# A change to a kernel

A Trainium2 kernel in raw Bass. Each change is traced through the code before it is run; then its result is given, and at the end why.

## The kernel

This version passes the check below.

~~~python
from contextlib import ExitStack
import concourse.bass as bass
from concourse import mybir
F32 = mybir.dt.float32
BF16 = mybir.dt.bfloat16
F16 = mybir.dt.float16
I32 = mybir.dt.int32
ALU = mybir.AluOpType
ACT = mybir.ActivationFunctionType
AX = mybir.AxisListType
P = 128
B = 1024
T = B // P
S = 16
D = 16
Q = S * D
F = 39
K = 16
H = D
R = 8
GF = P // (2 * R)
G = -(-F // GF)
W = GF * R
HI = 2 * GF
HP = H // 2
N1, N2 = 512, 256
M1, M2 = N1 // P, N2 // P
DC = 16
EPAD = Q + 2 * R
GA = 3
FIELDS_A = 10
LP = 125
LMAX = 10
T2 = T // 2
HB = T2 * P
def window_grid():
    width = S * K
    grid = []
    for g in range(G):
        fields = range(g * GF, min((g + 1) * GF, F))
        bounds = [(max(0, (width * i + width - 1) // F - R + 1), width * i // F) for i in fields]
        fits = [(q0, step) for q0 in range(bounds[0][0], bounds[0][1] + 1) for step in (6, 7)
                if all(lo <= q0 + 13 * (n // 2) + step * (n % 2) <= hi for n, (lo, hi) in enumerate(bounds))]
        grid.append(fits[0])
    return grid
GRID = window_grid()
assert GRID[GA][0] >= FIELDS_A * D - R and GRID[GA - 1][0] + 13 * 3 + 7 + R <= FIELDS_A * D
def small_tables(rows):
    return [(f, n // LP) for f, n in enumerate(rows) if n % LP == 0 and n <= LP * LMAX]
def tower(nc, ids, small_ids, tables, tab_small, x0, w_top1_z, w_top1_d, w_top2, dense_t, params, meets, pick, identity,
          small, out):
    NS = len(small)
    AT = [sum(j for f, j in small[:n]) for n in range(NS + 1)]
    SLOTS = AT[NS]
    large = [f for f in range(S) if f not in [f for f, j in small]]
    large_a = [f for f in large if f < FIELDS_A]
    large_b = [f for f in large if f >= FIELDS_A]
    NA = len([f for f, j in small if f < FIELDS_A])
    late = [[], list(range(NA, NA + 1)), list(range(NA + 1, NS))]
    oh_at = [2 * AT[n] for n in range(NA + 1)]
    for n in range(NA + 1, NS):
        oh_at.append(AT[n] - AT[NA + 1])
    assert AT[NS] - AT[NA + 1] <= 2 * AT[1]
    OH_SLOTS = 2 * AT[NA] + small[NA][1]
    with ExitStack() as ctx:
        def sb(name, shape, dt=F32):
            return ctx.enter_context(nc.sbuf_tensor(name, shape, dt))
        def psum(name, shape, dt=F32):
            return ctx.enter_context(nc.psum_tensor(name, shape, dt))
        def sem(name):
            return ctx.enter_context(nc.semaphore(name))
        ids_sb = sb("ids_sb", [P, T, S], I32)
        ident = sb("ident", [P, P])
        meets_sb = sb("meets_sb", [P, G, D, W], BF16)
        params_sb = sb("params_sb", [P, G * K + 2 * H + 2 + M1 + 2 * M2 + K + 2 + SLOTS])
        alpha_sb = params_sb[:, 0:G * K].rearrange("p (g k) -> p g k", k=K)
        w_sb = params_sb[:, G * K:G * K + 2 * H].rearrange("p (q h) -> p q h", h=H)
        hv_sb = params_sb[:, G * K + 2 * H:G * K + 2 * H + 2]
        b1_sb = params_sb[:, G * K + 2 * H + 2:][:, 0:M1]
        b2_sb = params_sb[:, G * K + 2 * H + 2 + M1:][:, 0:M2]
        w3_sb = params_sb[:, G * K + 2 * H + 2 + M1 + M2:][:, 0:M2]
        same_k = params_sb[:, G * K + 2 * H + 2 + M1 + 2 * M2:][:, 0:K]
        of_h = params_sb[:, G * K + 2 * H + 2 + M1 + 2 * M2 + K:][:, 0:2]
        slot_row = params_sb[:, G * K + 2 * H + 2 + M1 + 2 * M2 + K + 2:]
        alpha_pad = sb("alpha_pad", [P, G, 3, 2 * P - K], BF16)
        alpha3 = alpha_pad[:, :, :, P - K:P]
        alpha_r = sb("alpha_r", [P, G, K])
        zeros = sb("zeros", [P, 4 * P], BF16)
        wbd = sb("wbd", [P, 2, H, K])
        a1t_sb = sb("a1t_sb", [P, 2, 2, P])
        coef = sb("coef", [P, G, HP, 2, K])
        w1_sb = sb("w1_sb", [P, 2, N1])
        w1d_sb = sb("w1d_sb", [DC, N1])
        w2_sb = sb("w2_sb", [P, M1, N2])
        dense_sb = sb("dense_sb", [DC, B])
        tab3 = sb("tab3", [LP, SLOTS, 3, D], BF16)
        ids_rows = sb("ids_rows", [NS, B], I32)
        ids_rows16 = sb("ids_rows16", [P, B], F16)
        pick_sb = sb("pick_sb", [P, NS], F16)
        ids_bc = sb("ids_bc", [LP, NS, B], F16)
        onehot = sb("onehot", [LP, OH_SLOTS, HB], BF16)
        x_rep = sb("x_rep", [P, 2, G, HP, P])
        tab_sb, tab_r = [x_rep[0:LP, 1, g].rearrange("p c b -> p (c b)")[:, 0:SLOTS * D]
                         .rearrange("p (j d) -> p j d", d=D) for g in range(2)]
        e_sb = sb("e_sb", [P, T, EPAD])
        e_both = sb("e_both", [P, 2, G, R, 2, GF])
        x_sb = sb("x_sb", [P, G, HP, P])
        z_sb = sb("z_sb", [P, 2, 2, P])
        h1_sb = sb("h1_sb", [P, M1, P])
        h2_sb = sb("h2_sb", [P, M2, P])
        y_sb = sb("y_sb", [P, T])
        ea = [psum(f"ea{i}", [P, 4, P]) for i in range(2)]
        eb = [psum(f"eb{i}", [P, 4, P]) for i in range(2)]
        hp1 = [psum(f"hp1_{i}", [P, 4, P]) for i in range(2)]
        zp = psum("zp", [P, 4, P])
        hp2 = psum("hp2", [P, 4, P])
        h2_ps, y_ps = hp2[:, 0:M2, :], hp2[:, M2, 0:1]
        s_ids = sem("s_ids")
        s_ident = sem("s_ident")
        s_params = sem("s_params")
        s_meets = [sem(f"s_meets_{i}") for i in range(3)]
        s_small_ids = sem("s_small_ids")
        rows_zero = sem("rows_zero")
        rows_cast = sem("rows_cast")
        bc_done = sem("bc_done")
        s_tab = sem("s_tab")
        s_w1 = sem("s_w1")
        s_w2 = sem("s_w2")
        s_xa = [sem("s_xa_0"), sem("s_xa_1")]
        s_xb = [sem("s_xb_0"), sem("s_xb_1")]
        s_ea = [sem("s_ea_0"), sem("s_ea_1")]
        s_eb = [sem("s_eb_0"), sem("s_eb_1")]
        e_pad = sem("e_pad")
        ids_cast = sem("ids_cast")
        tab_step = sem("tab_step")
        tab_ready = sem("tab_ready")
        oh_ready = sem("oh_ready")
        oh_done = sem("oh_done")
        oh_taken = sem("oh_taken")
        split_step = sem("split_step")
        alpha_split = sem("alpha_split")
        wbd_ready = sem("wbd_ready")
        zeros_ready = sem("zeros_ready")
        pad_ready = sem("pad_ready")
        a1t_done = sem("a1t_done")
        a1t_copied = sem("a1t_copied")
        coef_done = sem("coef_done")
        coef_ready = sem("coef_ready")
        wina_ready = sem("wina_ready")
        winb_ready = sem("winb_ready")
        eta_done = sem("eta_done")
        etb_done = sem("etb_done")
        x_ready = sem("x_ready")
        z_done = sem("z_done")
        z_ready = sem("z_ready")
        h1_done = sem("h1_done")
        h1_ready = sem("h1_ready")
        h2_done = sem("h2_done")
        h2_ready = sem("h2_ready")
        y_done = sem("y_done")
        y_ready = sem("y_ready")
        s_out = sem("s_out")
        def flat(bank):
            return bank.rearrange("p a b -> p (a b)")
        def a1t_bank(g):
            return [zp, hp2][g % 2][:, 0:2, 0:W]
        def coef_bank(g):
            return flat([ea[0], ea[1], ea[0], ea[1], hp1[1]][g][:, 0:2, :])
        def bc_bank(n, half):
            return [ea, eb, hp1][min(n, 2)][half]
        def batch_part(n, late_part):
            return slice(0, T) if n < NA else slice(T2, T) if late_part else slice(0, T2)
        def oh_of(n, late_part, j):
            if n < NA:
                at = oh_at[n] + 2 * (j - AT[n])
                return onehot[:, at:at + 2, :].rearrange("p a b -> p (a b)")
            return onehot[:, oh_at[n] + j - AT[n], :]
        def oh_bank(n, late_part):
            chunks = batch_part(n, late_part)
            bank = hp1[n % 2] if late_part else eb[n % 2]
            return flat(bank[:])[:, 0:(chunks.stop - chunks.start) * 3 * D].rearrange("p (t s d) -> p t s d", s=3, d=D)
        def lookup_at(n, late_part):
            return NS + n - NA if late_part else n
        block = ctx.enter_context(nc.Block())
        @block.sync
        def _(sp):
            sp.dma_start(ids_sb[:], ids.rearrange("(p t) f -> p t f", t=T)).then_inc(s_ids, 16)
            def load_meets(n, gs):
                sp.dma_start(meets_sb[:, gs], meets[:, gs]).then_inc(s_meets[n], 16)
            sp.dma_start(ids_rows[:], small_ids).then_inc(s_small_ids, 16)
            sp.dma_start(pick_sb[:], pick).then_inc(s_small_ids, 16)
            sp.dma_start(params_sb[:], params).then_inc(s_params, 16)
            load_meets(0, slice(0, 1))
            sp.dma_start(tab_sb, tab_small).then_inc(s_tab, 16)
            load_meets(1, slice(1, 3))
            load_meets(2, slice(3, G))
            sp.dma_start(ident[:], identity).then_inc(s_ident, 16)
            def load_x0(t, slot, gs, landed):
                src = x0[bass.ds(t, 1), gs.start:gs.stop].rearrange("t g q n -> q (t g) n")
                for place in range(R):
                    sp.dma_start(x_rep[HI * place:HI * (place + 1), slot, gs.start:gs.stop, :, :]
                                 .rearrange("q g c b -> q g (c b)"), src).then_inc(landed, 16)
            load_x0(0, 0, range(GA), s_xa[0])
            load_x0(0, 0, range(GA, G), s_xb[0])
            sp.dma_start(w1_sb[:], w_top1_z.rearrange("(q p) n -> p q n", p=P)).then_inc(s_w1, 16)
            sp.dma_start(w1d_sb[:], w_top1_d).then_inc(s_w1, 16)
            sp.dma_start(dense_sb[:], dense_t).then_inc(s_w1, 16)
            sp.dma_start(w2_sb[:], w_top2.rearrange("(m p) n -> p m n", p=P)).then_inc(s_w2, 16)
            sp.wait_ge(tab_ready, 1)
            load_x0(1, 1, range(GA), s_xa[1])
            load_x0(1, 1, range(GA, G), s_xb[1])
            with sp.Fori(1, T // 2) as i:
                for slot in range(2):
                    sp.wait_ge(x_ready, (2 * i + slot - 2) * G + GA)
                    load_x0(2 * i + slot, slot, range(GA), s_xa[slot])
                    sp.wait_ge(x_ready, (2 * i + slot - 1) * G)
                    load_x0(2 * i + slot, slot, range(GA, G), s_xb[slot])
            sp.wait_ge(y_ready, T)
            sp.dma_start(out.rearrange("(p t) o -> p (t o)", t=T), y_sb[:]).then_inc(s_out, 16)
            sp.wait_ge(s_out, 16)
        @block.gpsimd
        def _(pool):
            nc.gpsimd.memset(e_sb[:, :, Q:], 0.0).then_inc(e_pad, 1)
            pool.wait_ge(s_ids, 16)
            for t in range(T):
                for s_e, fields in ((s_ea, large_a), (s_eb, large_b)):
                    if t >= 2:
                        pool.wait_ge(s_e[t % 2], 16 * len(fields) * (t // 2))
                    for f in fields:
                        pool.indirect_dma_start(e_sb[:, t, f * D:(f + 1) * D], None, tables[f],
                                                bass.IndirectOffsetOnAxis(ids_sb[:, t, f:f + 1], 0))\
                            .then_inc(s_e[t % 2], 16)
        @block.tensor
        def _(pe):
            def keep_warm(n):
                for _ in range(n):
                    nc.tensor.matmul(flat(hp1[0][:]), zeros[:, 0:P], zeros[:], start=True, stop=True)
            def spread_ids(n):
                if n >= 3:
                    pe.wait_ge(ids_cast, n)
                for half in range(2):
                    last = nc.tensor.matmul(flat(bc_bank(n, half)[0:LP]), pick_sb[:, n:n + 1].broadcast_to([P, LP]),
                                            ids_rows16[:, half * HB:(half + 1) * HB], start=True, stop=True)
                last.then_inc(bc_done, 1)
            def look_up(n, late_part):
                pe.wait_ge(oh_ready, lookup_at(n, late_part) + 1)
                if not late_part and n >= 2:
                    pe.wait_ge(oh_taken, n - 1)
                chunks = batch_part(n, late_part)
                for c in range(chunks.stop - chunks.start):
                    for j in range(AT[n], AT[n + 1]):
                        last = nc.tensor.matmul(oh_bank(n, late_part)[:, c, :, :],
                                                oh_of(n, late_part, j)[:, c * P:(c + 1) * P],
                                                tab3[:, j, :, :], start=(j == AT[n]), stop=(j == AT[n + 1] - 1))
                last.then_inc(oh_done, 1)
            def a1t(g):
                if g in (0, 1, 3):
                    pe.wait_ge(s_meets[(g + 1) // 2], 16)
                if g >= 2:
                    pe.wait_ge(a1t_copied, g - 1)
                for dh in range(2):
                    for d in range(D // 2):
                        for part in range(3):
                            first = dh == 0 and d == 0 and part == 0
                            last = nc.tensor.matmul(
                                a1t_bank(g)[:, dh, :], alpha_pad[:, g, part, P - K - K * d:2 * P - K - K * d],
                                meets_sb[:, g, dh * D // 2 + d, :], start=first,
                                stop=(d == D // 2 - 1 and part == 2), skip_group_check=True)
                last.then_inc(a1t_done, 1)
            def coefficients(g):
                pe.wait_ge(a1t_copied, g + 1)
                if g == 0:
                    pe.wait_ge(ids_cast, 1)
                if g in (2, 3):
                    pe.wait_ge(coef_ready, g - 1)
                if g == 4:
                    pe.wait_ge(ids_cast, NS)
                for dh in range(2):
                    last = nc.tensor.matmul(coef_bank(g), a1t_sb[:, g % 2, dh, :], wbd[:, dh, :, :],
                                            start=(dh == 0), stop=(dh == 1))
                last.then_inc(coef_done, 1)
            pe.wait_ge(zeros_ready, 1)
            keep_warm(7)
            pe.wait_ge(rows_cast, 1)
            pe.wait_ge(s_small_ids, 32)
            for n in range(3):
                spread_ids(n)
            pe.wait_ge(alpha_split, 1)
            a1t(0)
            a1t(1)
            pe.wait_ge(wbd_ready, 1)
            coefficients(0)
            a1t(2)
            spread_ids(3)
            pe.wait_ge(tab_ready, 1)
            look_up(0, False)
            coefficients(1)
            spread_ids(4)
            coefficients(2)
            look_up(1, False)
            spread_ids(5)
            a1t(3)
            look_up(2, False)
            a1t(4)
            look_up(3, False)
            def windows_a(t, slot):
                pe.wait_ge(wina_ready, t + 1)
                for g in range(GA):
                    last = nc.tensor.transpose(ea[slot][:, g, :],
                                               e_both[:, slot, g].rearrange("p r h i -> p (r h i)"), ident[:])
                last.then_inc(eta_done, 1)
            def windows_b(t, slot):
                pe.wait_ge(winb_ready, t + 1)
                for g in range(GA, G):
                    last = nc.tensor.transpose(eb[slot][:, g - GA, :],
                                               e_both[:, slot, g].rearrange("p r h i -> p (r h i)"), ident[:])
                last.then_inc(etb_done, 1)
            def z_sum(t, slot, g):
                pe.wait_ge(x_ready, t * G + g + 1)
                for pair in range(HP):
                    zh, c = pair // 4, pair % 4
                    last = nc.tensor.matmul(zp[32 * c:32 * c + 32, zh, :],
                                            coef[:, g, pair, :, :].rearrange("p h k -> p (h k)"),
                                            x_sb[:, g, pair, :],
                                            start=(g == 0 and zh == 0), stop=(g == G - 1), skip_group_check=True)
                last.then_inc(z_done, 1)
            def layer1(t, slot):
                for m in range(M1):
                    nc.tensor.matmul(hp1[m // 2][:, m % 2, :], w1d_sb[:, m * P:(m + 1) * P],
                                     dense_sb[:, bass.ds(t * P, P)], start=(m % 2 == 0), stop=False,
                                     skip_group_check=True)
                pe.wait_ge(z_ready, t + 1)
                for half in range(2):
                    for m in range(M1 // 2):
                        cols = slice((2 * half + m) * P, (2 * half + m + 1) * P)
                        for k in range(2):
                            last = nc.tensor.matmul(hp1[half][:, m, :], w1_sb[:, k, cols], z_sb[:, slot, k, :],
                                                    start=False, stop=(k == 1), skip_group_check=True)
                    last.then_inc(h1_done, 1)
            def layer2(t):
                for k in range(M1):
                    pe.wait_ge(h1_ready, M1 * t + k + 1)
                    for m in range(M2):
                        last = nc.tensor.matmul(h2_ps[:, m, :], w2_sb[:, k, m * P:(m + 1) * P], h1_sb[:, k, :],
                                                start=(k == 0 and m == 0), stop=(k == M1 - 1), skip_group_check=True)
                last.then_inc(h2_done, 1)
            def layer3(t):
                pe.wait_ge(h2_ready, t + 1)
                for k in range(M2):
                    last = nc.tensor.matmul(y_ps, h2_sb[:, k, :], w3_sb[:, k:k + 1],
                                            start=(k == 0), stop=(k == M2 - 1))
                last.then_inc(y_done, 1)
            def chunk(t, slot, first=False, last=False):
                if not first:
                    if isinstance(t, int) and t < len(late):
                        pe.wait_ge(oh_taken, NS + sum(len(n) for n in late[:t]))
                    layer1(t - 1, 1 - slot)
                if first:
                    coefficients(3)
                    coefficients(4)
                    look_up(4, False)
                    keep_warm(6)
                    look_up(5, False)
                    keep_warm(6)
                    pe.wait_ge(coef_ready, G)
                    z_sum(t, slot, 0)
                    pe.wait_ge(oh_taken, NS)
                    windows_b(t, slot)
                else:
                    windows_b(t, slot)
                    z_sum(t, slot, 0)
                z_sum(t, slot, 1)
                if not first:
                    layer2(t - 1)
                z_sum(t, slot, 2)
                if not last:
                    windows_a(t + 1, 1 - slot)
                z_sum(t, slot, 3)
                if isinstance(t, int) and t < len(late):
                    for n in late[t]:
                        look_up(n, True)
                if not first:
                    layer3(t - 1)
                z_sum(t, slot, 4)
            pe.wait_ge(s_ident, 16)
            pe.wait_ge(coef_ready, 3)
            windows_a(0, 0)
            chunk(0, 0, first=True)
            pe.wait_ge(s_w1, 48)
            pe.wait_ge(s_w2, 16)
            chunk(1, 1)
            chunk(2, 0)
            pe.wait_ge(oh_taken, 2 * NS - NA)
            with pe.Fori(0, 2) as i:
                chunk(2 * i + 3, 1)
                chunk(2 * i + 4, 0)
            chunk(T - 1, 1, last=True)
            layer1(T - 1, 1)
            layer2(T - 1)
            layer3(T - 1)
        @block.vector
        def _(dve):
            steps = [0]
            def step(ins):
                steps[0] += 1
                ins.then_inc(split_step, 1)
                dve.wait_ge(split_step, steps[0])
            def make_onehots(n, late_part, js=None):
                dve.wait_ge(ids_cast, n + 1)
                if late_part:
                    dve.wait_ge(oh_done, n + 1)
                elif n > NA:
                    dve.wait_ge(oh_done, 1)
                chunks = batch_part(n, late_part)
                for j in js or range(AT[n], AT[n + 1]):
                    last = nc.vector.tensor_scalar(oh_of(n, late_part, j), ids_bc[:, n, chunks.start * P:chunks.stop * P],
                                                   slot_row[0:LP, j:j + 1], None, ALU.is_equal)
                    if j == AT[n + 1] - 1:
                        last.then_inc(oh_ready, 1)
            def take_rows(n, late_part):
                dve.wait_ge(oh_done, lookup_at(n, late_part) + 1)
                f = small[n][0]
                nc.vector.tensor_reduce(e_sb[:, batch_part(n, late_part), f * D:(f + 1) * D],
                                        oh_bank(n, late_part).rearrange("p t s d -> p t d s"),
                                        AX.X, ALU.add).then_inc(oh_taken, 1)
            nc.vector.memset(zeros[:], 0.0).then_inc(zeros_ready, 1)
            nc.vector.memset(ids_rows16[:], 0.0).then_inc(rows_zero, 1)
            nc.vector.memset(alpha_pad[:], 0.0).then_inc(pad_ready, 1)
            dve.wait_ge(s_small_ids, 32)
            dve.wait_ge(rows_zero, 1)
            nc.vector.tensor_copy(ids_rows16[0:NS], ids_rows[:]).then_inc(rows_cast, 1)
            dve.wait_ge(pad_ready, 1)
            dve.wait_ge(s_params, 16)
            step(nc.vector.tensor_copy(alpha3[:, :, 0, :], alpha_sb))
            step(nc.vector.tensor_tensor(alpha_r[:], alpha_sb, alpha3[:, :, 0, :], ALU.subtract))
            step(nc.vector.tensor_copy(alpha3[:, :, 1, :], alpha_r[:]))
            nc.vector.tensor_tensor(alpha3[:, :, 2, :], alpha_r[:], alpha3[:, :, 1, :], ALU.subtract)\
              .then_inc(alpha_split, 1)
            for dh in range(2):
                last = nc.vector.scalar_tensor_tensor(
                    out=wbd[:, dh, :, :], in0=w_sb[:, dh, :].unsqueeze(2).broadcast_to([P, H, K]),
                    scalar=hv_sb[:, dh:dh + 1], in1=same_k.unsqueeze(1).broadcast_to([P, H, K]),
                    op0=ALU.mult, op1=ALU.mult)
            last.then_inc(wbd_ready, 1)
            make_onehots(0, False, range(AT[0], AT[1] // 2))
            dve.wait_ge(tab_step, 1)
            nc.vector.tensor_tensor(tab_r, tab_sb, tab3[:, :, 0, :], ALU.subtract).then_inc(tab_step, 1)
            make_onehots(0, False, range(AT[1] // 2, AT[1]))
            dve.wait_ge(tab_step, 3)
            nc.vector.tensor_tensor(tab3[:, :, 2, :], tab_r, tab3[:, :, 1, :], ALU.subtract).then_inc(tab_ready, 1)
            make_onehots(1, False)
            make_onehots(2, False)
            take_rows(0, False)
            take_rows(1, False)
            make_onehots(3, False)
            take_rows(2, False)
            make_onehots(4, False)
            make_onehots(5, False)
            take_rows(3, False)
            take_rows(4, False)
            def products(t, slot, uses, g):
                if g == 0:
                    dve.wait_ge(s_xa[slot], 16 * R * (uses + 1))
                    dve.wait_ge(eta_done, t + 1)
                if g == GA:
                    dve.wait_ge(s_xb[slot], 16 * R * (uses + 1))
                    dve.wait_ge(etb_done, t + 1)
                if not (isinstance(t, int) and t == 0):
                    dve.wait_ge(z_done, (t - 1) * G + g + 1)
                window = ea[slot][:, g, :] if g < GA else eb[slot][:, g - GA, :]
                nc.vector.tensor_tensor(x_sb[:, g, :, :], x_rep[:, slot, g, :, :],
                                        window.unsqueeze(1).broadcast_to([P, HP, P]), ALU.mult).then_inc(x_ready, 1)
            NL = 2 * G - 1
            slots = [(n, j) for n in range(NA, NS) for j in range(AT[n], AT[n + 1])]
            late_slots = [slots[len(slots) * max(0, i - G) // NL:len(slots) * max(0, min(i + 1 - G, NL)) // NL]
                          for i in range(3 * G)]
            for t in range(3):
                for g in range(G):
                    products(t, t % 2, t // 2, g)
                    if t == 0 and g == 0:
                        take_rows(5, False)
                    if g == G - 1:
                        for n in late[t]:
                            take_rows(n, True)
                    for n, j in late_slots[G * t + g]:
                        make_onehots(n, True, [j])
            with dve.Fori(0, 2) as i:
                for g in range(G):
                    products(2 * i + 3, 1, i + 1, g)
                for g in range(G):
                    products(2 * i + 4, 0, i + 2, g)
            for g in range(G):
                products(T - 1, 1, T // 2 - 1, g)
        @block.scalar
        def _(act):
            def cast_ids(n):
                act.wait_ge(bc_done, n + 1)
                for half in range(2):
                    last = nc.scalar.copy(ids_bc[:, n, half * HB:(half + 1) * HB], flat(bc_bank(n, half)[0:LP]))
                last.then_inc(ids_cast, 1)
            def copy_a1t(g):
                act.wait_ge(a1t_done, g + 1)
                if g >= 2:
                    act.wait_ge(coef_done, g - 1)
                for dh in range(2):
                    last = nc.scalar.copy(
                        a1t_sb[:, g % 2, dh, :].rearrange("p (r h i) -> p r h i", h=2, i=GF),
                        a1t_bank(g)[:, dh, :].rearrange("p (r i) -> p r i", i=GF).unsqueeze(2).broadcast_to([P, R, 2, GF]))
                last.then_inc(a1t_copied, 1)
            def copy_coefficients(g):
                act.wait_ge(coef_done, g + 1)
                found = coef_bank(g).rearrange("p (c h k) -> p c h k", h=2, k=K)
                for h in range(2):
                    last = nc.scalar.activation(coef[:, g, :, h, :], found[:, :, h, :], ACT.Copy,
                                                scale=of_h[:, h:h + 1])
                last.then_inc(coef_ready, 1)
            def take_windows(t, slot, gs):
                for g in gs:
                    q0, stp = GRID[g]
                    base = e_sb[:, bass.ds(t, 1), q0:q0 + R]
                    src = bass.AP(tensor=base.tensor, offset=base.offset,
                                  ap=[base.ap[0], [1, R], [0, 2], [13, GF // 2], [stp, 2]])
                    last = nc.scalar.copy(e_both[:, slot, g].rearrange("p r h (j m) -> p r h j m", m=2), src)
                return last
            def windows_a(t, slot, uses):
                act.wait_ge(s_ea[slot], 16 * len(large_a) * (uses + 1))
                if not (isinstance(t, int) and t < 2):
                    act.wait_ge(eta_done, t - 1)
                take_windows(t, slot, range(GA)).then_inc(wina_ready, 1)
            def windows_b(t, slot, uses):
                act.wait_ge(s_eb[slot], 16 * len(large_b) * (uses + 1))
                if not (isinstance(t, int) and t < 2):
                    act.wait_ge(etb_done, t - 1)
                take_windows(t, slot, range(GA, G)).then_inc(winb_ready, 1)
            def copy_z(t, slot):
                act.wait_ge(z_done, (t + 1) * G)
                nc.scalar.copy(z_sb[:, slot, :, :], zp[:, 0:2, :]).then_inc(z_ready, 1)
            def relu1(t):
                for m in range(M1):
                    act.wait_ge(h1_done, 2 * t + 1 + m // 2)
                    nc.scalar.activation(h1_sb[:, m, :], hp1[m // 2][:, m % 2, :], ACT.Relu,
                                         bias=b1_sb[:, m:m + 1]).then_inc(h1_ready, 1)
            def relu2(t):
                act.wait_ge(h2_done, t + 1)
                for m in range(M2):
                    last = nc.scalar.activation(h2_sb[:, m, :], h2_ps[:, m, :], ACT.Relu, bias=b2_sb[:, m:m + 1])
                last.then_inc(h2_ready, 1)
            def copy_y(t):
                act.wait_ge(y_done, t + 1)
                nc.scalar.copy(y_sb[:, bass.ds(t, 1)], y_ps).then_inc(y_ready, 1)
            def chunk(t, slot, uses, first=False, last=False):
                windows_b(t, slot, uses)
                if not first:
                    relu1(t - 1)
                if not last:
                    windows_a(t + 1, 1 - slot, uses + slot)
                if not first:
                    relu2(t - 1)
                    copy_y(t - 1)
                copy_z(t, slot)
            cast_ids(0)
            act.wait_ge(s_tab, 16)
            nc.scalar.copy(tab3[:, :, 0, :], tab_sb).then_inc(tab_step, 1)
            cast_ids(1)
            act.wait_ge(s_params, 16)
            copy_a1t(0)
            cast_ids(2)
            act.wait_ge(tab_step, 2)
            nc.scalar.copy(tab3[:, :, 1, :], tab_r).then_inc(tab_step, 1)
            copy_a1t(1)
            copy_coefficients(0)
            copy_a1t(2)
            cast_ids(3)
            copy_coefficients(1)
            copy_coefficients(2)
            cast_ids(4)
            cast_ids(5)
            copy_a1t(3)
            copy_a1t(4)
            act.wait_ge(e_pad, 1)
            act.wait_ge(oh_taken, NA)
            windows_a(0, 0, 0)
            copy_coefficients(3)
            copy_coefficients(4)
            act.wait_ge(oh_taken, NS)
            chunk(0, 0, 0, first=True)
            chunk(1, 1, 0)
            chunk(2, 0, 1)
            with act.Fori(0, 2) as i:
                chunk(2 * i + 3, 1, i + 1)
                act.wait_ge(oh_taken, 2 * NS - NA)
                chunk(2 * i + 4, 0, i + 2)
            chunk(T - 1, 1, T // 2 - 1, last=True)
            relu1(T - 1)
            relu2(T - 1)
            copy_y(T - 1)
def kernel(**inputs):
    import numpy as np
    import ml_dtypes
    import concourse.bacc as bacc
    from concourse.bass_utils import run_bass_kernel_spmd as run
    nc = bacc.Bacc("TRN2", target_bir_lowering=False, num_devices=1)
    arrays = {}
    def give(name, a):
        a = np.ascontiguousarray(a)
        arrays["in_" + name] = a
        return nc.dram_tensor("in_" + name, a.shape, mybir.dt.from_np(a.dtype), kind="ExternalInput").ap()
    dense = np.asarray(inputs["dense_ctx"])
    w_top1 = np.asarray(inputs["W_top1"])
    ids = give("ids", inputs["ids"])
    tables = [give(f"tbl_{f}", inputs[f"tbl_{f}"]) for f in range(S)]
    x0_rows = np.zeros((B, G * GF, H), np.float32)
    x0_rows[:, 0:F] = np.asarray(inputs["r_x0"])
    x0 = give("r_x0", x0_rows.reshape(P, T, G, GF, HP, 2).transpose(1, 2, 5, 3, 4, 0).reshape(T, G, HI, HP * P))
    w_top1_z = give("w_top1_z", w_top1[0:K * H].reshape(K, H, N1).transpose(1, 0, 2).reshape(K * H, N1))
    w_top1_d = give("w_top1_d", w_top1[K * H:])
    w_top2 = give("w_top2", inputs["W_top2"])
    dense_t = give("dense_t", dense.reshape(P, T, DC).transpose(2, 1, 0).reshape(DC, B))
    alpha_rows = np.zeros((G * P, K), np.float32)
    alpha_rows[0:S * F] = np.asarray(inputs["L0_rec_alpha"])
    params = np.concatenate(
        [alpha_rows.reshape(G, P, K).transpose(1, 0, 2).reshape(P, G * K),
         np.asarray(inputs["L0_rec_w"]).transpose(2, 0, 1).reshape(2, P, H).transpose(1, 0, 2).reshape(P, 2 * H),
         np.asarray(inputs["L0_rec_hv"])[:, :, 0].T.reshape(2, P).T,
         np.asarray(inputs["b_top1"]).reshape(M1, P).T,
         np.asarray(inputs["b_top2"]).reshape(M2, P).T,
         np.asarray(inputs["W_top3"]).reshape(M2, P).T], axis=1)
    small = small_tables([inputs[f"tbl_{f}"].shape[0] for f in range(S)])
    tab_small = give("tab_small", np.concatenate([np.asarray(inputs[f"tbl_{f}"]).reshape(LP, j, D) for f, j in small],
                                                 axis=1))
    ids_small = np.asarray(inputs["ids"])[:, [f for f, j in small]]
    small_ids = give("small_ids", ids_small.reshape(P, T, len(small)).transpose(2, 1, 0).reshape(len(small), B))
    starts = np.array([q0 + 13 * (m // 2) + step * (m % 2) for q0, step in GRID for m in range(GF)])
    n = np.arange(P)[:, None, None, None, None]
    g = np.arange(G)[None, :, None, None, None]
    d = np.arange(D)[None, None, :, None, None]
    i = np.arange(GF)[None, None, None, None, :]
    r = np.arange(R)[None, None, None, :, None]
    field = g * GF + i
    flat = D * (g * P + n) + d
    meet = (n // S == i) & (field < F) & (flat // F == starts[field] + r)
    meets = give("meets", meet.reshape(P, G, D, W).astype(ml_dtypes.bfloat16))
    p = np.arange(P)[:, None]
    of_h = p % HI // GF == np.arange(2)[None, :]
    rows = [p * j + np.arange(j)[None, :] for f, j in small]
    params = give("params", np.concatenate([params, p % K == np.arange(K)[None, :], of_h] + rows, axis=1)
                  .astype(np.float32))
    pick = give("pick", np.eye(P, len(small), dtype=np.float16))
    identity = give("identity", np.eye(P, dtype=np.float32))
    out = nc.dram_tensor("out_y", (B, 1), F32, kind="ExternalOutput").ap()
    tower(nc, ids, small_ids, tables, tab_small, x0, w_top1_z, w_top1_d, w_top2, dense_t, params, meets, pick, identity,
          small, out)
    result = run(nc, [arrays], core_ids=[0])
    return result.results[0]["out_y"]
~~~

## The check

Each version is built for the chip and then run in the instruction-level simulator with its race detector on. The run must end, and the outputs must be finite and agree with the reference within bounds. A version can fail by a data race, a semaphore race, a deadlock, NaN or inf, wrong values, a read of memory that it has not written, or a refusal by the build. The simulator fills memory that was never written with NaN and refuses most reads of bytes that still belong to an earlier tile.

## Change 1, to the kernel above

~~~diff
--- before.py
+++ after.py
@@ -24,7 +24,7 @@
 HI = 2 * GF
 HP = H // 2
 N1, N2 = 512, 256
-M1, M2 = N1 // P, N2 // P
+M1 = N1 // P
 DC = 16
 EPAD = Q + 2 * R
 GA = 3
@@ -47,7 +47,7 @@
 assert GRID[GA][0] >= FIELDS_A * D - R and GRID[GA - 1][0] + 13 * 3 + 7 + R <= FIELDS_A * D
 def small_tables(rows):
     return [(f, n // LP) for f, n in enumerate(rows) if n % LP == 0 and n <= LP * LMAX]
-def tower(nc, ids, small_ids, tables, tab_small, x0, w_top1_z, w_top1_d, w_top2, dense_t, params, meets, pick, identity,
+def tower(nc, ids, small_ids, tables, tab_small, x0, w_top1_z, w_top1_d, w_top2, b_top2, w_top3, dense_t, params, meets, pick, identity,
           small, out):
     NS = len(small)
     AT = [sum(j for f, j in small[:n]) for n in range(NS + 1)]
@@ -72,16 +72,14 @@
         ids_sb = sb("ids_sb", [P, T, S], I32)
         ident = sb("ident", [P, P])
         meets_sb = sb("meets_sb", [P, G, D, W], BF16)
-        params_sb = sb("params_sb", [P, G * K + 2 * H + 2 + M1 + 2 * M2 + K + 2 + SLOTS])
+        params_sb = sb("params_sb", [P, G * K + 2 * H + 2 + M1 + K + 2 + SLOTS])
         alpha_sb = params_sb[:, 0:G * K].rearrange("p (g k) -> p g k", k=K)
         w_sb = params_sb[:, G * K:G * K + 2 * H].rearrange("p (q h) -> p q h", h=H)
         hv_sb = params_sb[:, G * K + 2 * H:G * K + 2 * H + 2]
         b1_sb = params_sb[:, G * K + 2 * H + 2:][:, 0:M1]
-        b2_sb = params_sb[:, G * K + 2 * H + 2 + M1:][:, 0:M2]
-        w3_sb = params_sb[:, G * K + 2 * H + 2 + M1 + M2:][:, 0:M2]
-        same_k = params_sb[:, G * K + 2 * H + 2 + M1 + 2 * M2:][:, 0:K]
-        of_h = params_sb[:, G * K + 2 * H + 2 + M1 + 2 * M2 + K:][:, 0:2]
-        slot_row = params_sb[:, G * K + 2 * H + 2 + M1 + 2 * M2 + K + 2:]
+        same_k = params_sb[:, G * K + 2 * H + 2 + M1:][:, 0:K]
+        of_h = params_sb[:, G * K + 2 * H + 2 + M1 + K:][:, 0:2]
+        slot_row = params_sb[:, G * K + 2 * H + 2 + M1 + K + 2:]
         alpha_pad = sb("alpha_pad", [P, G, 3, 2 * P - K], BF16)
         alpha3 = alpha_pad[:, :, :, P - K:P]
         alpha_r = sb("alpha_r", [P, G, K])
@@ -107,14 +105,16 @@
         x_sb = sb("x_sb", [P, G, HP, P])
         z_sb = sb("z_sb", [P, 2, 2, P])
         h1_sb = sb("h1_sb", [P, M1, P])
-        h2_sb = sb("h2_sb", [P, M2, P])
+        h2_sb = sb("h2_sb", [P, N2])
+        h2w_sb = sb("h2w_sb", [P, N2])
+        b2_sb = sb("b2_sb", [P, N2])
+        w3_sb = sb("w3_sb", [P, N2])
         y_sb = sb("y_sb", [P, T])
         ea = [psum(f"ea{i}", [P, 4, P]) for i in range(2)]
         eb = [psum(f"eb{i}", [P, 4, P]) for i in range(2)]
         hp1 = [psum(f"hp1_{i}", [P, 4, P]) for i in range(2)]
         zp = psum("zp", [P, 4, P])
         hp2 = psum("hp2", [P, 4, P])
-        h2_ps, y_ps = hp2[:, 0:M2, :], hp2[:, M2, 0:1]
         s_ids = sem("s_ids")
         s_ident = sem("s_ident")
         s_params = sem("s_params")
@@ -126,6 +126,7 @@
         s_tab = sem("s_tab")
         s_w1 = sem("s_w1")
         s_w2 = sem("s_w2")
+        s_w3 = sem("s_w3")
         s_xa = [sem("s_xa_0"), sem("s_xa_1")]
         s_xb = [sem("s_xb_0"), sem("s_xb_1")]
         s_ea = [sem("s_ea_0"), sem("s_ea_1")]
@@ -157,7 +158,6 @@
         h1_ready = sem("h1_ready")
         h2_done = sem("h2_done")
         h2_ready = sem("h2_ready")
-        y_done = sem("y_done")
         y_ready = sem("y_ready")
         s_out = sem("s_out")
         def flat(bank):
@@ -206,6 +206,8 @@
             sp.dma_start(w1d_sb[:], w_top1_d).then_inc(s_w1, 16)
             sp.dma_start(dense_sb[:], dense_t).then_inc(s_w1, 16)
             sp.dma_start(w2_sb[:], w_top2.rearrange("(m p) n -> p m n", p=P)).then_inc(s_w2, 16)
+            sp.dma_start(b2_sb[:], b_top2.broadcast_to([P, N2])).then_inc(s_w3, 16)
+            sp.dma_start(w3_sb[:], w_top3.broadcast_to([P, N2])).then_inc(s_w3, 16)
             sp.wait_ge(tab_ready, 1)
             load_x0(1, 1, range(GA), s_xa[1])
             load_x0(1, 1, range(GA, G), s_xb[1])
@@ -338,18 +340,13 @@
                                                     start=False, stop=(k == 1), skip_group_check=True)
                     last.then_inc(h1_done, 1)
             def layer2(t):
+                if not (isinstance(t, int) and t == 0):
+                    pe.wait_ge(h2_ready, t)
                 for k in range(M1):
                     pe.wait_ge(h1_ready, M1 * t + k + 1)
-                    for m in range(M2):
-                        last = nc.tensor.matmul(h2_ps[:, m, :], w2_sb[:, k, m * P:(m + 1) * P], h1_sb[:, k, :],
-                                                start=(k == 0 and m == 0), stop=(k == M1 - 1), skip_group_check=True)
+                    last = nc.tensor.matmul(flat(hp2[:])[:, 0:N2], h1_sb[:, k, :], w2_sb[:, k, :],
+                                            start=(k == 0), stop=(k == M1 - 1))
                 last.then_inc(h2_done, 1)
-            def layer3(t):
-                pe.wait_ge(h2_ready, t + 1)
-                for k in range(M2):
-                    last = nc.tensor.matmul(y_ps, h2_sb[:, k, :], w3_sb[:, k:k + 1],
-                                            start=(k == 0), stop=(k == M2 - 1))
-                last.then_inc(y_done, 1)
             def chunk(t, slot, first=False, last=False):
                 if not first:
                     if isinstance(t, int) and t < len(late):
@@ -359,9 +356,8 @@
                     coefficients(3)
                     coefficients(4)
                     look_up(4, False)
-                    keep_warm(6)
                     look_up(5, False)
-                    keep_warm(6)
+                    keep_warm(2)
                     pe.wait_ge(coef_ready, G)
                     z_sum(t, slot, 0)
                     pe.wait_ge(oh_taken, NS)
@@ -375,12 +371,10 @@
                 z_sum(t, slot, 2)
                 if not last:
                     windows_a(t + 1, 1 - slot)
-                z_sum(t, slot, 3)
                 if isinstance(t, int) and t < len(late):
                     for n in late[t]:
                         look_up(n, True)
-                if not first:
-                    layer3(t - 1)
+                z_sum(t, slot, 3)
                 z_sum(t, slot, 4)
             pe.wait_ge(s_ident, 16)
             pe.wait_ge(coef_ready, 3)
@@ -397,7 +391,6 @@
             chunk(T - 1, 1, last=True)
             layer1(T - 1, 1)
             layer2(T - 1)
-            layer3(T - 1)
         @block.vector
         def _(dve):
             steps = [0]
@@ -474,6 +467,14 @@
             slots = [(n, j) for n in range(NA, NS) for j in range(AT[n], AT[n + 1])]
             late_slots = [slots[len(slots) * max(0, i - G) // NL:len(slots) * max(0, min(i + 1 - G, NL)) // NL]
                           for i in range(3 * G)]
+            def output(t):
+                dve.wait_ge(h2_done, t + 1)
+                if not (isinstance(t, int) and t == 0):
+                    dve.wait_ge(y_ready, t)
+                nc.vector.tensor_tensor(h2_sb[:], flat(hp2[:])[:, 0:N2], b2_sb[:], ALU.add).then_inc(h2_ready, 1)
+                dve.wait_ge(h2_ready, t + 1)
+                nc.vector.scalar_tensor_tensor(out=h2w_sb[:], in0=h2_sb[:], scalar=0.0, in1=w3_sb[:], op0=ALU.max,
+                                               op1=ALU.mult, accum_out=y_sb[:, bass.ds(t, 1)]).then_inc(y_ready, 1)
             for t in range(3):
                 for g in range(G):
                     products(t, t % 2, t // 2, g)
@@ -484,13 +485,21 @@
                             take_rows(n, True)
                     for n, j in late_slots[G * t + g]:
                         make_onehots(n, True, [j])
+                if t == 1:
+                    dve.wait_ge(s_w3, 32)
+                if t >= 1:
+                    output(t - 1)
             with dve.Fori(0, 2) as i:
                 for g in range(G):
                     products(2 * i + 3, 1, i + 1, g)
+                output(2 * i + 2)
                 for g in range(G):
                     products(2 * i + 4, 0, i + 2, g)
+                output(2 * i + 3)
             for g in range(G):
                 products(T - 1, 1, T // 2 - 1, g)
+            output(T - 2)
+            output(T - 1)
         @block.scalar
         def _(act):
             def cast_ids(n):
@@ -540,23 +549,12 @@
                     act.wait_ge(h1_done, 2 * t + 1 + m // 2)
                     nc.scalar.activation(h1_sb[:, m, :], hp1[m // 2][:, m % 2, :], ACT.Relu,
                                          bias=b1_sb[:, m:m + 1]).then_inc(h1_ready, 1)
-            def relu2(t):
-                act.wait_ge(h2_done, t + 1)
-                for m in range(M2):
-                    last = nc.scalar.activation(h2_sb[:, m, :], h2_ps[:, m, :], ACT.Relu, bias=b2_sb[:, m:m + 1])
-                last.then_inc(h2_ready, 1)
-            def copy_y(t):
-                act.wait_ge(y_done, t + 1)
-                nc.scalar.copy(y_sb[:, bass.ds(t, 1)], y_ps).then_inc(y_ready, 1)
             def chunk(t, slot, uses, first=False, last=False):
                 windows_b(t, slot, uses)
                 if not first:
                     relu1(t - 1)
                 if not last:
                     windows_a(t + 1, 1 - slot, uses + slot)
-                if not first:
-                    relu2(t - 1)
-                    copy_y(t - 1)
                 copy_z(t, slot)
             cast_ids(0)
             act.wait_ge(s_tab, 16)
@@ -592,8 +590,6 @@
                 chunk(2 * i + 4, 0, i + 2)
             chunk(T - 1, 1, T // 2 - 1, last=True)
             relu1(T - 1)
-            relu2(T - 1)
-            copy_y(T - 1)
 def kernel(**inputs):
     import numpy as np
     import ml_dtypes
@@ -615,6 +611,8 @@
     w_top1_z = give("w_top1_z", w_top1[0:K * H].reshape(K, H, N1).transpose(1, 0, 2).reshape(K * H, N1))
     w_top1_d = give("w_top1_d", w_top1[K * H:])
     w_top2 = give("w_top2", inputs["W_top2"])
+    b_top2 = give("b_top2", np.asarray(inputs["b_top2"]).reshape(1, N2))
+    w_top3 = give("w_top3", np.asarray(inputs["W_top3"]).reshape(1, N2))
     dense_t = give("dense_t", dense.reshape(P, T, DC).transpose(2, 1, 0).reshape(DC, B))
     alpha_rows = np.zeros((G * P, K), np.float32)
     alpha_rows[0:S * F] = np.asarray(inputs["L0_rec_alpha"])
@@ -622,9 +620,7 @@
         [alpha_rows.reshape(G, P, K).transpose(1, 0, 2).reshape(P, G * K),
          np.asarray(inputs["L0_rec_w"]).transpose(2, 0, 1).reshape(2, P, H).transpose(1, 0, 2).reshape(P, 2 * H),
          np.asarray(inputs["L0_rec_hv"])[:, :, 0].T.reshape(2, P).T,
-         np.asarray(inputs["b_top1"]).reshape(M1, P).T,
-         np.asarray(inputs["b_top2"]).reshape(M2, P).T,
-         np.asarray(inputs["W_top3"]).reshape(M2, P).T], axis=1)
+         np.asarray(inputs["b_top1"]).reshape(M1, P).T], axis=1)
     small = small_tables([inputs[f"tbl_{f}"].shape[0] for f in range(S)])
     tab_small = give("tab_small", np.concatenate([np.asarray(inputs[f"tbl_{f}"]).reshape(LP, j, D) for f, j in small],
                                                  axis=1))
@@ -648,7 +644,7 @@
     pick = give("pick", np.eye(P, len(small), dtype=np.float16))
     identity = give("identity", np.eye(P, dtype=np.float32))
     out = nc.dram_tensor("out_y", (B, 1), F32, kind="ExternalOutput").ap()
-    tower(nc, ids, small_ids, tables, tab_small, x0, w_top1_z, w_top1_d, w_top2, dense_t, params, meets, pick, identity,
+    tower(nc, ids, small_ids, tables, tab_small, x0, w_top1_z, w_top1_d, w_top2, b_top2, w_top3, dense_t, params, meets, pick, identity,
           small, out)
     result = run(nc, [arrays], core_ids=[0])
     return result.results[0]["out_y"]
~~~

### Trace

1. The diff in order.
- `M2` is deleted. `tower` gains `b_top2` and `w_top3`.
- `params_sb` loses 2*M2 columns. `same_k`, `of_h` and `slot_row` shift.
- `h2_sb` becomes [P, 256]. `h2w_sb`, `b2_sb` and `w3_sb` are new [P, 256] buffers.
- `h2_ps`, `y_ps` and `y_done` go, and `s_w3` arrives.
- SP gets two broadcast loads that increment `s_w3`.
- `layer2` now puts batch on the partitions of bank hp2 and waits on `h2_ready`. `layer3` goes.
- `keep_warm` shrinks from 6+6 to 2. The late look-ups move in front of `z_sum(t, slot, 3)`.
- VectorE gets `output(t)`, and ScalarE loses `relu2` and `copy_y`.
- The host packing follows these changes.

2. Names and columns. Every former use of `M2` is removed or rewritten. The host concatenates 80 + 32 + 2 + 4 columns, then 16 from `p % K`, 2 from `of_h`, and the rows. The views start at 118 for `same_k`, 134 for `of_h` and 136 for `slot_row`. These agree.

3. New loads. `b_top2` is (1, 256) in DRAM, broadcast to [128, 256] as a DMA source. The Trainium skill allows a repeated source. Each load adds 16 to `s_w3`, and VectorE waits for 32 at t == 1 before `output(0)`. That is the full sum of both loads, so a partial completion cannot meet it. Later outputs follow on the same queue.

4. Arithmetic. `matmul(flat(hp2[:])[:, 0:N2], h1_sb[:, k, :], w2_sb[:, k, :])` contracts over 128 hidden rows and leaves [batch 128, 256] in 1 KiB of one bank. `w2_sb[p, k, n]` is W_top2[k*128+p, n], and `h1_sb[p, k, b]` is hidden unit k*128+p. The column order n matches `reshape(1, N2)` for both the bias and W_top3. Then `(h2 max 0) * w3` is summed into column t. Batch lane b, column t is example b*T+t, as the output DMA `(p t)` expects. The start flag is on k == 0 only, and the four matmuls form one group in the bank. No second group is open in hp2: the last a1t user, a1t(3), was copied before `coefficients(3)` through `a1t_copied` >= 4.

5. Legality of `output`. The add has one PSUM input and one SBUF input with a 4-byte SBUF output, within the one-PSUM-input rule of the Trainium skill's PSUM page. The `scalar_tensor_tensor` reads two SBUF tensors that both start at partition 0, so they share a quadrant and are not the hang case. `accum_out` is [P, 1] at `bass.ds(t, 1)`, fp32. Its reduction is taken to be the free-dimension sum; no printed line states this, so a small doubt stays.

6. VectorE hazards inside `output`. Is `h2_sb` read too early? The add increments `h2_ready`, and `dve.wait_ge(h2_ready, t + 1)` follows, which closes the same-engine read-after-write. Is `h2_sb` or `h2w_sb` overwritten under the previous product? `dve.wait_ge(y_ready, t)` precedes the next add, so product t-1 has finished.

7. Bank hp2. `output(t)` waits for `h2_done` >= t+1. `layer2(t)` waits for `h2_ready` >= t, so the add of t-1 has finished reading before the bank is rewritten. At t=0 there is no earlier output. In the loop with i=0, chunk(3) runs layer2(2) with a wait for 2, met by output(1). Chunk(4) runs layer2(3) with a wait for 3, met by output(2). At the end layer2(7) waits for 7, met by output(6). No ScalarE access to hp2 remains in this phase.

8. Removed waits: `h1_sb`. ScalarE formerly waited on `h2_done` in `relu2(t-1)` before `relu1(t)` overwrote `h1_sb`. Can `relu1(t)` now overtake the readers in `layer2(t-1)`? `relu1(t)` waits for `h1_done` >= 2t+1, from `layer1(t)`. PE issues that in chunk t+1, after `layer2(t-1)` in chunk t. The TensorE page says matmuls complete in program order, so the readers are finished. For t=7, layer2(6) sits in chunk(7), before the closing layer1(7). Closed.

9. Removed waits: hp1, z_sb, zp. `layer1(t-1)` overwrites hp1 after `layer2(t-2)` waited for every `h1_ready` of t-2. `copy_z(t)` reuses the z slot of t-2, whose readers in layer1(t-2) precede the `h1_done` values ScalarE has awaited. `z_sum(t, slot, 0)` follows layer1(t-1), which waits for `z_ready` >= t, so zp has been read. None of these used the deleted waits.

10. Moved look-ups. They write `hp1[n % 2]`, whose relu1 readers finished before the last matmul of layer2(t-1), still earlier in the chunk. Does the earlier place deadlock? In chunk(2), `look_up` waits for one-hots that VectorE finishes at index 13, after products(2, 3). That product waits for `z_done` >= 9, from chunk 1, not for z_sum(2, 3). The i=14 slice is empty, since min(i+1-G, 9) is already 9 at i=13. In chunk(1), products(1, 3) waits for `z_done` >= 4, from chunk 0. `take_rows` then runs after products(t, 4), which waits only for `z_done` >= 5t. The next layer1 waits for `oh_taken`. Closed.

11. Cycle check on the new chain. VectorE order is products(1), output(0), products(2), output(1), then products(3), output(2), products(4), output(3), and so on. output(0) needs layer2(0), in PE chunk(1) after z_sum(1, 1). That needs x_ready 7, already issued by products(1, 1), and relu1(0), which ScalarE runs in its chunk(1) after windows_b(1). In chunk(2) layer2(1) needs output(0), which is ahead of products(2). A middle trip, i=1: products(5), output(4) needs layer2(4) in chunk(5), which needs output(3), already earlier. Last: products(7), output(6), output(7). layer2(7) needs output(6) and relu1(7), and relu1(7) needs layer1(7) and so copy_z(7). None needs output(7). No cycle.

12. Count at the end. Outputs are 0, 1, then 2, 3, 4, 5, then 6, 7: eight increments. `sp.wait_ge(y_ready, T)` asks for 8 before `y_sb` leaves. The increment is on the instruction that writes the accumulator.

13. `keep_warm`. It writes hp1[0], whose id copies are finished by the `ids_cast` >= NS wait in `coefficients(4)`. Fewer repeats alter timing only, and `look_up(4)` and `look_up(5)` use the eb banks. The banks ea and eb are otherwise unchanged. SBUF growth is about 3 KiB per partition.

14. Weighing. The riskiest new access is the ScalarE rewrite of `h1_sb` after its `h2_done` wait was removed; it is closed by `act.wait_ge(h1_done, 2 * t + 1 + m // 2)` together with matmul order. The hp2 handover is closed by `pe.wait_ge(h2_ready, t)`. What remains is the builder's treatment of `accum_out`. The forecast is a pass.

Verdict before the run: it passes the check (chance of passing: 87 in 100).

### Result

The version passed the check.

## Why change 1 passed

A near version failed with a data race:

~~~text
RaceCondition: Single-core race (core 0)
WRITE(h2_sb) without proper synchronization with prior op READ(h2_sb) which is DVE instruction #157, but this WRITE is only synchronized with DVE instructions through #156.
Prior Instruction I-2049 : DVE TensorScalarPtr wait:S[h2_ready]>=7 out=[dt.float32@h2w_sb_set:[[256, 128], [1, 256]], dt.float32@y_sb_set+6:[[8, 128], [1, 1]]] in=[dt.float32@h2_sb_set:[[256, 128], [1, 256]], 0, dt.float32@w3_sb_set:[[256, 128], [1, 256]]] op0=AluOpType.max reverse0=False op1=AluOpType.mult reverse1=False apply_transpose=False is_tensor_scalar_addr=False is_scalar_tensor_tensor=True is_tensor_tensor_scan=False negate_second_output=False  update:S[y_ready]++1
[cut]
~~~

From that version to this one:

~~~diff
--- before.py
+++ after.py
@@ -25,5 +25,5 @@
 HP = H // 2
 N1, N2 = 512, 256
-M1, M2 = N1 // P, N2 // P
+M1 = N1 // P
 DC = 16
 EPAD = Q + 2 * R
@@ -470,4 +470,6 @@
             def output(t):
                 dve.wait_ge(h2_done, t + 1)
+                if not (isinstance(t, int) and t == 0):
+                    dve.wait_ge(y_ready, t)
                 nc.vector.tensor_tensor(h2_sb[:], flat(hp2[:])[:, 0:N2], b2_sb[:], ALU.add).then_inc(h2_ready, 1)
                 dve.wait_ge(h2_ready, t + 1)
~~~

The riskiest place is the reuse of `h2_sb` from one `output` call to the next. The product reads `h2_sb`, and the next call's `tensor_tensor` writes it on the same engine. `dve.wait_ge(y_ready, t)` stands before that add. Since each product increments `y_ready` once, the wait means products 0 to t-1 have completed.

The near version lacks that wait. Its message names the prior read: `wait:S[h2_ready]>=7` and `y_sb_set+6` make it the product of `output(6)`, DVE #157. The unsynchronized WRITE is then likely the add of `output(7)`, ordered only through #156, likely the add that `h2_ready` covers.

Earlier pairs likely escape because `output(t + 1)` waits for `layer2(t + 1)`. PE issues that after `z_sum` work that needs `x_ready` from products issued behind `output(t)`. No products follow `output(6)`, so `h2_done` >= 8 says nothing about #157.

The deciding rule comes from the message: the checker wants a same-engine write after read on VectorE ordered by a wait or an explicit drain. The Vector page describes a DRAIN between operations, and demands a semaphore only for a read after a write. Whether the near version would harm a chip was not run. The removal of `M2` is not the repair.

The trace in hindsight. The forecast was right. Step 6 decided it: it asked about overwriting `h2_sb` and closed on `dve.wait_ge(y_ready, t)`, the line the near version lacks. Step 14 ranks the ScalarE rewrite of `h1_sb` as riskiest, while the near run broke at `h2_sb`. Step 5 took the `accum_out` sum on a guess ("no printed line states this"); the pass settles it for the simulator. Step 10 closes the moved look-ups without forming the wait of `take_rows` in the t = 1 trip, which needs field NA's late one-hots made by slice index 8. That depends on table sizes that are not printed; the pass settles it for these inputs.

To carry over. When a reduction moves into back-to-back operations on one engine that reuse a scratch buffer, check that a wait on the last reader's increment precedes the next write, above all at the loop's tail, where no other work carries the order.
